# A change to a kernel

A Trainium2 kernel in raw Bass for eight cores. Each change is traced through the code before it is run; then its result is given, and at the end why.

## The inputs

From the reference program:

~~~python
kernel_name = 'mk_sandwich_d1_jaxref_1024_5518d8'
def setup_inputs(seed: int = 0):
    np.random.seed(seed)
    _w = jnp.asarray
    def _L0_attn_setup():
        import jax, jax.numpy as jnp
        from jax import lax
        import numpy as np
        D_MODEL = 1024
        D_STATE = 16
        D_CONV = 4
        EXPAND = 2
        D_INNER = EXPAND * D_MODEL
        B, L = (2, 2048)
        key = jax.random.key(seed)
        ks = jax.random.split(key, 8)
        s = 0.02
        x = jax.random.normal(ks[0], (B, L, D_MODEL), dtype=jnp.float32)
        in_proj_w = jax.random.normal(ks[1], (D_MODEL, 2 * D_INNER), dtype=jnp.float32) * s
        conv_w = jax.random.normal(ks[2], (D_INNER, 1, D_CONV), dtype=jnp.float32) * 0.2
        conv_b = jax.random.normal(ks[3], (D_INNER,), dtype=jnp.float32) * 0.02
        x_proj_w = jax.random.normal(ks[4], (D_INNER, 2 * D_STATE + 1), dtype=jnp.float32) * s
        dt_w = jax.random.normal(ks[5], (D_INNER,), dtype=jnp.float32) * 0.1
        dt_b = jnp.full((D_INNER,), -2.0, dtype=jnp.float32)
        A_log = jnp.log(jnp.broadcast_to(jnp.arange(1, D_STATE + 1, dtype=jnp.float32), (D_INNER, D_STATE)))
        Dp = jnp.ones((D_INNER,), dtype=jnp.float32)
        out_proj_w = jax.random.normal(ks[6], (D_INNER, D_MODEL), dtype=jnp.float32) * s
        return {'x': x, 'in_proj_w': in_proj_w, 'conv_w': conv_w, 'conv_b': conv_b, 'x_proj_w': x_proj_w, 'dt_w': dt_w, 'dt_b': dt_b, 'A_log': A_log, 'D': Dp, 'out_proj_w': out_proj_w}
    _L0_attn_in = _L0_attn_setup()
    def _L0_ffn_setup():
        import jax, jax.numpy as jnp
        import numpy as np
        B, L, D = (2, 2048, 1024)
        E = 15
        H = D * 1
        K = 3
        T = 1.0
        key = jax.random.key(seed)
        ks = jax.random.split(key, 12)
        s = 0.02
        return {'x': jax.random.normal(ks[0], (B, L, D), dtype=jnp.float32), 'router_W': jax.random.normal(ks[1], (D, E), dtype=jnp.float32) * s, 'router_b': jnp.zeros((E,), dtype=jnp.float32), 'sW1': jax.random.normal(ks[2], (D, H), dtype=jnp.float32) * s, 'sb1': jnp.zeros((H,), dtype=jnp.float32), 'sW2': jax.random.normal(ks[3], (H, D), dtype=jnp.float32) * s, 'sb2': jnp.zeros((D,), dtype=jnp.float32), 'eW1': jax.random.normal(ks[4], (E, D, H), dtype=jnp.float32) * s, 'eb1': jnp.zeros((E, H), dtype=jnp.float32), 'eW2': jax.random.normal(ks[5], (E, H, D), dtype=jnp.float32) * s, 'eb2': jnp.zeros((E, D), dtype=jnp.float32)}
    _L0_ffn_in = _L0_ffn_setup()
    _d = {
        "L0_attn_x": _L0_attn_in["x"],
        "L0_attn_in_proj_w": _L0_attn_in["in_proj_w"],
        "L0_attn_conv_w": _L0_attn_in["conv_w"],
        "L0_attn_conv_b": _L0_attn_in["conv_b"],
        "L0_attn_x_proj_w": _L0_attn_in["x_proj_w"],
        "L0_attn_dt_w": _L0_attn_in["dt_w"],
        "L0_attn_dt_b": _L0_attn_in["dt_b"],
        "L0_attn_A_log": _L0_attn_in["A_log"],
        "L0_attn_D": _L0_attn_in["D"],
        "L0_attn_out_proj_w": _L0_attn_in["out_proj_w"],
        "L0_ffn_router_W": _L0_ffn_in["router_W"],
        "L0_ffn_router_b": _L0_ffn_in["router_b"],
        "L0_ffn_sW1": _L0_ffn_in["sW1"],
        "L0_ffn_sb1": _L0_ffn_in["sb1"],
        "L0_ffn_sW2": _L0_ffn_in["sW2"],
        "L0_ffn_sb2": _L0_ffn_in["sb2"],
        "L0_ffn_eW1": _L0_ffn_in["eW1"],
        "L0_ffn_eb1": _L0_ffn_in["eb1"],
        "L0_ffn_eW2": _L0_ffn_in["eW2"],
        "L0_ffn_eb2": _L0_ffn_in["eb2"],
    }
    _x0 = _d["L0_attn_x"]
    _d["L0_attn_x"] = jax.random.normal(jax.random.fold_in(jax.random.key(seed), 1), (8, 2048, 1024), dtype=_x0.dtype)
    del _x0
    return _d
~~~

## The kernel

This version passes the check below. Parts that the changes do not touch are left out, as marked.

~~~python
import contextlib
import numpy as np
import concourse.bass as bass
import concourse.mybir as mybir
from concourse.bass_utils import run_bass_kernel_spmd
F32 = mybir.dt.float32
F16 = mybir.dt.float16
BF16 = mybir.dt.bfloat16
I32 = mybir.dt.int32
U32 = mybir.dt.uint32
AL = mybir.AluOpType
ACT = mybir.ActivationFunctionType
AX = mybir.AxisListType
D = 1024
DI = 2048
L = 2048
# ... lines 17 to 19 left out
T = 512
NQ = L // T
NB = L // 128
EPS = 1e-5
XR = 20
# ... lines 25 to 30 left out
LAST = 256
KC = {}
NCW = 0
# ... lines 34 to 42 left out
    def put(self, engine, step, *task):
        engine.setdefault(step, []).append(task)
        self.end = max(self.end, step + 1)
class Unit:
    def __init__(self, half, expert, part, buf, lead):
        self.half, self.expert, self.part, self.buf, self.lead = half, expert, part, buf, lead
        self.routed = expert < NE
        self.at = {}
def make_units():
    out, pieces = [], []
    def run(members, slots):
        first = len(out)
        for n, (half, expert, part, buf) in enumerate(members):
            out.append(Unit(half, expert, part, buf, n > 0))
        todo = [("mT", first, a) for a in range(2) if out[first].routed]
        for i in range(first, len(out)):
            more = i + 1 < len(out) and out[i + 1].routed
            todo += [("w1", i, c) for c in range(4)]
            todo += [("mT", i + 1, 0)] if more else []
            todo += [("w2", i, 0, 0), ("w2", i, 0, 1)]
            todo += [("mT", i + 1, 1)] if more else []
            todo += [("w2", i, 1, 0), ("w2", i, 1, 1)]
        for t in todo:
            step = next(slots)
            out[t[1]].at[(t[0],) + t[2:]] = step
            pieces.append((step, t))
        return step + 1
    def each(start, *counts):
        n = 0
        while True:
            step = start + n
            for _ in range(counts[n % len(counts)] if step < LAST + 9 else 1):
# ... lines 75 to 83 stand in the diff
    s = run([(0, 12, 0, 1)], each(max(s, LAST + 9), 1))
    s = run([(1, 15, 2, 2)], each(s, 1))
    s = run([(1, 15, 3, 2), (0, 13, 0, 0), (0, 14, 0, 1)], each(s, 1))
    run([(1, e, 0, (0, 2, 1, 3)[e % 4]) for e in range(NE)], each(s, 1))
    return out, pieces
UNITS, PIECES = make_units()
END1 = PIECES[-1][0]
def before(i):
    for k in range(i - 1, -1, -1):
        if UNITS[k].buf == UNITS[i].buf:
# ... lines 94 to 97 left out
def shared(n):
    return [i for i, u in enumerate(UNITS) if not u.routed and 4 * u.half + u.part == n][0]
# ... lines 100 to 111 left out
def make_plan():
    p = Plan()
    for tb in range(4):
# ... lines 115 to 119 left out
    for g in range(NG + 1):
        if g < NG:
            p.put(p.pe, -1, "xin", 0, g)
            p.put(p.act, -1, "ev_xin", 0, g)
# ... lines 124 to 148 stand in the diff
                p.put(p.act, t + 2, "ev_logit", q - 1, tb)
        if q == NQ:
            for tb in range(4):
                t = o + 2 + 2 * tb
                for half in range(2):
                    p.put(p.pe, t - 1 + half, "op", q - 1, half, tb)
                    p.put(p.act, t + half, "ev_op", q - 1, half, tb)
                p.put(p.dve, t, "st2", q - 1, tb)
                p.put(p.act, t + 2, "norm2", q - 1, tb)
                p.put(p.dve, t + 1, "x2", q - 1, tb)
                f = UNITS[S14].at[("w1", 0)]
# ... lines 160 to 163 left out
                p.put(p.act, n + 2, "ev_logit", q - 1, tb)
            for tb in range(4):
# ... lines 166 to 189 stand in the diff
                p.put(p.pe, o + 58 + g, "zin", q + 1, g)
                p.put(p.act, o + 59 + g, "ev_zin", q + 1, g)
            p.put(p.act, o + 62, "siluz", q + 1, 0)
        if q in (2, 4):
            h = q // 2 - 1
            a = UNITS[shared(2 * q - 2)].at[("w1", 3)] + (5 if q == 2 else 6)
            b, c, d = (a + 3, a + 5, a + 6) if q == 2 else (a + 6, a + 8, a + 9)
            p.put(p.dve, a, "r_max", h)
# ... lines 198 to 217 left out
    for i, u in enumerate(UNITS):
        if loads(i) and early(i):
            k = before(i)
            for m in range(2):
                for piece in range(2):
                    at = 64 + 9 if k < 0 else UNITS[k].at[("w1", 2 * piece + 1) if m == 0 else ("w2", piece, 1)] + 1
# ... lines 224 to 251 left out
        self.xt, self.xl = [], []
        for tb in range(4):
# ... lines 254 to 273 left out
def build_program():
# ... lines 275 to 282 left out
    x_in = din("x", (L, D))
    w_in = din("w_in", (8, 128, 4096))
    w_out = din("w_out", (2, 2, 128, 4096))
    pk_c = din("pk_c", (128, NCW))
# ... lines 287 to 293 left out
    e_b2 = din("e_b2", (16, D))
# ... lines 295 to 300 left out
    scr_dt = dscr("scr_dt", (NQ, T), F32)
# ... lines 302 to 307 left out
    with st:
# ... lines 309 to 314 left out
        kc = sb("kc", (128, NCW))
# ... lines 316 to 342 left out
        ds = sb("ds", (128, 4 * T))
# ... lines 344 to 350 left out
        bch = sb("bch", (32, T), F16)
        xt = sb("xt", (128, 2, D))
        xl = sb("xl", (128, 2, D), BF16)
# ... lines 354 to 356 left out
        mv2 = sb("mv2", (128, 4, 8))
        mv3 = sb("mv3", (128, 2, 4))
# ... lines 359 to 399 left out
        bcd = dte
        bcs = xr[0:16, XR - 4:XR, :].rearrange("p a n -> p (a n)").bitcast(F32)
# ... lines 402 to 406 left out
        d_c, d_f, d_m = sem("d_c"), sem("d_f"), sem("d_m")
        d_xt, d_w, d_dg, d_dd = sems("d_xt", 2), sems("d_w", 2), sems("d_dg", 2), sems("d_dd", 2)
        d_ws, d_wf, d_wx, d_wxs = sems("d_ws", 2), sems("d_wf", 2), sems("d_wx", 4), sem("d_wxs")
        d_dgs = sems("d_dgs", 6)
        d_bcs, d_dtr = sem("d_bcs"), sem("d_dtr")
        d_br, d_cr = sems("d_br", 4), sems("d_cr", 4)
        d_wo, d_ce, d_wo3, d_b1, d_cw = sem("d_wo"), sems("d_ce", 2), sems("d_wo3", 2), sem("d_b1"), sem("d_cw")
# ... lines 414 to 421 left out
        v_x2, v_out, v_chain = sem("v_x2"), sem("v_out"), sem("v_chain")
# ... lines 423 to 426 left out
        a_chain, a_fev, a_tev, a_cev = sem("a_chain"), sem("a_fev"), sem("a_tev"), sem("a_cev")
        a_n1, a_n2, a_n3, a_n4 = sem("a_n1"), sem("a_n2"), sem("a_n3"), sem("a_n4")
        a_sx, a_sz = sem("a_sx"), sem("a_sz")
        a_dt, a_a, a_rex, a_relu, a_bc = sem("a_dt"), sem("a_a"), sem("a_rex"), sem("a_relu"), sem("a_bc")
# ... lines 431 to 435 left out
            return w[:, piece * 4096:(piece + 1) * 4096]
        def diag0(g):
# ... lines 438 to 447 stand in the diff
            if q < NQ - 1:
                return xgu[:, tb, :]
            return xlnT[:, 2 * tb:2 * tb + 2, :].rearrange("p a n -> p (a n)")
# ... lines 451 to 453 left out
        def xc(h, b):
            if h == 0:
                return ds[:, (b % 2) * D:(b % 2 + 1) * D]
# ... lines 457 to 463 left out
        def fbk(task):
            return FB[od.f[task] % 2]
        XT_IX = {key: n for n, key in enumerate(od.xt)}
        XL_IX = {key: n for n, key in enumerate(od.xl)}
# ... lines 468 to 478 left out
        def u_read(i):
            return 4 * min(3, UNITS[i].at[("mT", 0)] // 64)
        LOAD_IX, RT_IX, count, n_rt = {}, {}, {}, 0
        for i, u in enumerate(UNITS):
# ... lines 483 to 487 left out
        def e_done(i, m, piece):
            return (d_ep if early(i) else d_e[UNITS[i].buf])[2 * m + piece]
        LAST_F = max(n for task, n in od.f.items())
# ... lines 491 to 497 stand in the diff
                    else:
                        sy.wait_ge(d_x2s[n % 2], X2_VAL[od.xt[n - 2]])
                        if pk == "l2":
                            sy.wait_ge(a_n3, 4 * pa + pb + 1)
                blk = 4 * a + b
                src = x_in[blk * 128:(blk + 1) * 128, :]
                sy.dma_start(xt[:, n % 2, :], src).then_inc(d_xt[n % 2], 16)
# ... lines 505 to 520 left out
            def load_dg(n):
                q, g = n // 16 + 1, n % 16
                if n >= 2:
                    sy.wait_ge(p_f, od.f[("conv", (n - 2) // 16 + 1, (n - 2) % 16)] + 1)
                sy.wait_ge(d_dgs[g % 6], 16 * (g // 6 + 1))
                sy.dma_start(dg[:, n % 2, :], scr_dg[g][:, 0:512]).then_inc(d_dg[n % 2], 16)
            def load_dd(s_):
                if s_ >= 2:
                    sy.wait_ge(p_y, 4 * (s_ - 2) + 1)
                sy.wait_ge(d_dgs[s_ % 16 % 6], 16 * (s_ % 16 // 6 + 1))
# ... lines 531 to 539 stand in the diff
                sy.dma_start(dtr[:], scr_dt[q:q + 1, :].partition_broadcast(128)).then_inc(d_dtr, 16)
            def load_b(q, j):
                if q >= 1:
# ... lines 543 to 552 left out
            def store_x2(q, tb):
                n = XT_IX[("l2", q, tb)]
                sy.wait_ge(v_x2, 4 * q + tb + 1)
                blk = 4 * q + tb
                sy.dma_start(scr_x2[blk * 128:(blk + 1) * 128, :], xt[:, n % 2, :]).then_inc(d_x2s[n % 2], 16)
            def store_x3(q, tb):
                n = XL_IX[("l2", q, tb)]
                sy.wait_ge(a_n3, 4 * q + tb + 1)
                blk = 4 * (q % 2) + tb
                sy.dma_start(scr_x3[q // 2][blk * 128:(blk + 1) * 128, :], xl[:, n % 2, :]).then_inc(d_x3s[n % 2], 16)
            def load_o3(u):
# ... lines 564 to 567 left out
                sy.dma_start(w_o3[:, u, :], scr_out[1, u]).then_inc(d_wo3[u], 16)
            def load_e(i, m, piece):
# ... lines 570 to 579 left out
                else:
                    sy.wait_ge(p_y, LAST)
                    sy.wait_ge(p_f, od.f[("op", NQ - 1, 1, 3)] + 1)
# ... lines 583 to 592 left out
            def load_xc(h, b):
                for slot in range(2):
                    sy.wait_ge(d_x2s[slot], X2_VAL[last_of(od.xt, slot, 2 * h + 1)])
# ... lines 596 to 609 left out
            def load_cg(h, b):
# ... lines 611 to 615 left out
                done = 1 + max(i for i, u in enumerate(UNITS) if u.half == h)
# ... lines 617 to 620 left out
                sy.dma_start(cg(h, b), scr_y[h].rearrange("(t k) n -> t (k n)", k=4)[128 * b:128 * (b + 1), :]
                             ).then_inc(d_xc[b], 16)
            def store_out(h, b):
# ... lines 624 to 637 stand in the diff
                sy.dma_start(scr_dg[g], diag0(g)).then_inc(d_dgs[g % 6], 16)
                if g % 4 == 3:
                    sy.wait_ge(d_wx[g // 4], 16)
                    sy.dma_start(scr_in[g // 4], w_first[:, g // 4, :]).then_inc(d_wxs, 16)
            n_xt, n_unit, n_dg, n_dd = 4, 0, 0, 0
            while n_dd < 2:
                load_dd(n_dd)
                n_dd += 1
            store_bc(0)
# ... lines 647 to 653 stand in the diff
                sy.wait_ge(d_wf[n], 16)
                sy.dma_start(scr_in[od.units[n][2]], wr[:, n, :]).then_inc(d_ws[n], 16)
            n_unit = 2
            for step in range(0, plan.end):
                s_, j_ = step // 4, step % 4
                q_, r_ = step // 64, step % 64
                if step < LAST:
                    if j_ == 0:
                        while n_dd < min(64, s_ + 2):
                            load_dd(n_dd)
                            n_dd += 1
                while n_unit < len(od.units):
# ... lines 666 to 670 left out
                        sy.wait_ge(d_wf[n_unit % 2], 16 * (n_unit // 2 + 1))
                        sy.dma_start(scr_in[u[2]], wr[:, n_unit % 2, :]).then_inc(d_ws[n_unit % 2], 16)
# ... lines 673 to 679 stand in the diff
                    store_bc(q_ + 1)
                if step < LAST - 4 and r_ >= 60:
                    load_b(q_ + 1, r_ - 60)
                if step < LAST - 4 and r_ >= 61:
                    load_c(q_ + 1, r_ - 61)
                if 1 <= q_ < NQ and r_ == 0:
                    load_c(q_, 3)
                if 1 <= q_ < NQ:
# ... lines 688 to 702 stand in the diff
                    load_o3(step > LAST - 32)
                if step in (LAST - 2, LAST - 1):
                    load_xt(n_xt)
                    n_xt += 1
                if step > LAST and step - LAST in (5, 7, 9, 11):
                    tb = (step - LAST - 5) // 2
                    store_x2(NQ - 1, tb)
                    if tb < 2:
                        load_xt(n_xt)
                        n_xt += 1
                    if tb < 2:
                        store_x3(NQ - 1, tb)
# ... lines 715 to 730 left out
        def pool_prog(g):
# ... lines 732 to 736 left out
            def gather(i, a):
# ... lines 738 to 741 left out
                g.wait_ge(v_x2, u_read(i))
                for slot in range(2):
                    g.wait_ge(d_x3s[slot], X3_VAL[last_of(od.xl, slot, 2 * x.half + 1)])
# ... lines 745 to 770 left out
            def store_y(i, rw):
                x = UNITS[i]
                g.wait_ge(a_cev, 4 * i + 2 + rw + 1)
                if x.routed:
                    g.indirect_dma_start(scr_y[x.half], bass.IndirectOffsetOnAxis(sinfo[:, x.half, 2 * x.expert + rw, 2:3], 0),
                                         ysc[:, rw, :], None, bounds_check=bound, oob_is_err=False
                                         ).then_inc(d_ys[rw], 16)
                else:
                    row = 256 * x.part + 128 * rw
                    g.dma_start(scr_y[x.half].rearrange("(t k) n -> t k n", k=4)[row:row + 128, 3, :],
# ... lines 781 to 790 stand in the diff
            n_cast, n_first = 0, 2
            for step in range(0, plan.end):
# ... lines 793 to 815 left out
        def dve_prog(v):
            cnt = [0]
            def chain(inst):
                inst.then_inc(v_chain, 1)
                cnt[0] += 1
                v.wait_ge(v_chain, cnt[0])
            def stats(src, mv, done):
                v.bn_stats(bst[:, 0, :], src[:, 0:512])
                chain(v.bn_stats(bst[:, 1, :], src[:, 512:1024]))
                chain(v.bn_aggr(mv[:, 0:2], bst[:]))
                v.tensor_scalar(mv[:, 2:3], mv[:, 0:1], -1.0, None, AL.mult).then_inc(done, 1)
            def st2(q, tb):
                v.wait_ge(a_fev, od.f[("op", q, 1, tb)] + 1)
                stats(usl(q, tb), mv2[:, tb, :], v_s2)
            def x2(q, tb):
# ... lines 831 to 836 stand in the diff
                    v.wait_ge(v_x2, n + 1)
                    if tb == 0:
                        v.wait_ge(a_n3, n - 1)
                    elif tb >= 2:
                        v.wait_ge(a_n3, n - 1)
                    stats(xt[:, x_n % 2, :], mv3[:, n % 2, :], v_s3)
            def st4(h, b):
# ... lines 844 to 847 left out
                chain(v.bn_stats(bst[:, 1, :], ps[1][:]))
                chain(v.bn_aggr(mv4[:, n % 2, 0:2], bst[:]))
                v.tensor_scalar(mv4[:, n % 2, 2:3], mv4[:, n % 2, 0:1], -1.0, None, AL.mult).then_inc(v_s4, 1)
            def fin(h, b):
                n = 8 * h + b
                v.wait_ge(a_n4, n + 1)
                for dh in range(2):
                    out = xc(h, b)[:, dh * 512:(dh + 1) * 512]
                    inst = v.scalar_tensor_tensor(out, banks(h, b)[dh][:], mv4[:, n % 2, 3:4], out, AL.mult, AL.add)
# ... lines 857 to 863 left out
            def r_top(h):
# ... lines 865 to 875 left out
                for k in range(3):
                    inst = v.tensor_tensor(oh[:, k], k_ioe.unsqueeze(1).broadcast_to((128, HB, NE)),
# ... lines 878 to 886 left out
            def r_slot(h):
# ... lines 888 to 891 left out
                chain(v.tensor_scalar(slm[:], rank, CAP - 0.5, 8192.0, AL.is_gt, AL.mult))
                chain(v.tensor_add(sls[:], rank, k_ios.unsqueeze(1).broadcast_to((128, HB, NE))))
                chain(v.tensor_max(slm[:], slm[:], sls[:]))
                for k in range(3):
                    chain(v.tensor_mul(sls[:], oh[:, k], slm[:]))
                    chain(v.reduce_sum(slf[:, k, :], sls[:], AX.X))
                v.tensor_tensor(sli[:, h], slf[:], k_over.rearrange("p (k b) -> p k b", k=3), AL.min)
# ... lines 899 to 901 left out
                chain(v.reduce_max(big[:, h:h + 1], rkc[0:1, 128:128 + NE], AX.X))
                if h == 1:
# ... lines 904 to 910 stand in the diff
                v.tensor_copy(info[:, :, :, 2], k_whr[:, 1]).then_inc(k_inf, 1)
                v.memset(av[:, :, :, 0:2], 0.0)
                v.memset(bv[:, :, :, 0:2], 0.0)
                for g in range(NG):
                    if g >= 6:
                        v.wait_ge(d_dgs[g % 6], 16 * (g // 6))
                        v.wait_ge(p_f, od.f[("conv", 0, g - 6)] + 1)
                    for k in range(4):
                        v.tensor_scalar(diag0(g)[:, k * 128:(k + 1) * 128], k_eyh, k_conv_w[:, g, k:k + 1], None, AL.mult)
                    v.tensor_scalar(diag0(g)[:, 512:640], k_eyh, k_d[:, g:g + 1], None, AL.mult).then_inc(k_dia, 1)
            def dbx(step):
                s_, j = step // 4, step % 4
                q, g = s_ // 16, s_ % 16
                if j == 0:
                    v.wait_ge(a_dt, s_ + 1)
                    v.wait_ge(a_sx, 4 * q + g // 4 + 1)
# ... lines 927 to 933 left out
            def scans(step):
# ... lines 935 to 939 left out
                v.tensor_tensor_scan(hv[:].rearrange("p n t -> p (n t)"),
                                     av[:, step % 2].rearrange("p n t -> p (n t)"),
                                     bv[:, step % 2].rearrange("p n t -> p (n t)"), 0.0,
                                     AL.mult, AL.add).then_inc(v_scan, 1)
# ... lines 944 to 984 left out
        def act_prog(s):
            cnt = [0]
            def chain(inst):
                inst.then_inc(a_chain, 1)
                cnt[0] += 1
                s.wait_ge(a_chain, cnt[0])
            def rstd(mv, scale=1.0):
                chain(s.activation(mv[:, 3:4], mv[:, 1:2], ACT.Ln, bias=EPS, scale=scale))
                chain(s.activation(mv[:, 3:4], mv[:, 3:4], ACT.Exp, scale=-0.5))
                chain(s.activation(mv[:, 2:3], mv[:, 3:4], ACT.Identity, scale=mv[:, 2:3]))
            def wait_f(task):
                s.wait_ge(p_f, od.f[task] + 1)
            def stats(src, mv, junk):
                chain(s.activation(junk, src, ACT.Identity, accum_out=mv[:, 0:1]))
                chain(s.activation(mv[:, 2:3], mv[:, 0:1], ACT.Identity, scale=-1.0 / D))
                chain(s.activation(junk, src, ACT.Square, bias=mv[:, 2:3], accum_out=mv[:, 1:2]))
                rstd(mv, 1.0 / D)
            def norm1(q, tb):
                n = 4 * q + tb
# ... lines 1004 to 1018 stand in the diff
                    if pk == "l1":
                        s.wait_ge(p_f, od.f[("lnT", pq, ptb)] + 1)
                    else:
                        s.wait_ge(p_f, od.f[("x3T", pq, ptb)] + 1)
                        s.wait_ge(d_x3s[l_n % 2], X3_VAL[od.xl[l_n - 2]])
            def norm2(q, tb):
                n = 4 * q + tb
                x_n = XT_IX[("l2", q, tb)]
                mv = mv2[:, tb, :]
# ... lines 1028 to 1045 stand in the diff
                x_n, l_n = XT_IX[("l2", q, tb)], XL_IX[("l2", q, tb)]
                mv = mv3[:, n % 2, :]
                s.wait_ge(v_x2, n + 1)
                wait_xl(l_n)
                if q == NQ - 1:
# ... lines 1051 to 1057 stand in the diff
                n = 8 * h + b
                mv = mv4[:, n % 2, :]
                s.wait_ge(v_s4, n + 1)
                rstd(mv)
                s.wait_ge(d_xc[b], 48 * h + 32)
                s.activation(xc(h, b), xc(h, b), ACT.Identity, bias=mv[:, 2:3]).then_inc(a_n4, 1)
            def ev_lnT(q, tb):
                wait_f(("lnT", q, tb))
                s.copy(xlnT[:, :, tb * 128:(tb + 1) * 128],
                       fbk(("lnT", q, tb))[:].bitcast(BF16).rearrange("p (k n) -> p k n", k=8)).then_inc(a_fev, 1)
            def ev_xin(q, g):
                n = 16 * q + g
                if n >= 2:
                    s.wait_ge(p_f, od.f[("conv", (n - 2) // 16, (n - 2) % 16)] + 1)
# ... lines 1072 to 1074 left out
                wait_f(("xin", q, g))
                s.copy(carry[:, g, 0:3], fbk(("xin", q, g))[:, T - 3:T])
                s.copy(upre[:, n % 2, 3:T + 3], fbk(("xin", q, g))[:]).then_inc(a_fev, 1)
            def ev_conv(q, g):
                wait_f(("conv", q, g))
# ... lines 1080 to 1083 left out
                s.activation(xr[:, xs(q, g), :], fbk(("conv", q, g))[:], ACT.Identity,
                             bias=k_conv_b[:, g:g + 1]).then_inc(a_fev, 1)
            def silux(q, b):
                s.wait_ge(a_fev, od.f[("conv", q, 4 * b + 3)] + 1)
                sl = xs(q, 4 * b)
                s.activation(xr[:, sl:sl + 4, :], xr[:, sl:sl + 4, :], ACT.Silu).then_inc(a_sx, 1)
            def ev_zin(q, g):
                wait_f(("zin", q, g))
# ... lines 1092 to 1094 left out
                s.copy(zr[:, xs(q, g), :], fbk(("zin", q, g))[:]).then_inc(a_fev, 1)
            def siluz(q, b):
                s.wait_ge(a_fev, od.f[("zin", q, 4 * b + 3)] + 1)
                sl = xs(q, 4 * b)
                s.activation(zr[:, sl:sl + 4, :], zr[:, sl:sl + 4, :], ACT.Silu).then_inc(a_sz, 1)
            def ev_xproj(q):
# ... lines 1101 to 1108 stand in the diff
                if half == 0 and tb == 0:
                    if q < NQ - 1:
                        last = [i for i, u in enumerate(UNITS) if u.at[("w1", 3)] < od.step[task]]
                        if last:
                            s.wait_ge(p_w1, 4 * (last[-1] + 1))
                    else:
                        s.wait_ge(a_fev, od.f[("zin", q, NG - 1)] + 1)
                dst = usl(q, tb)[:, half * 512:(half + 1) * 512]
# ... lines 1117 to 1123 stand in the diff
                wait_f(task)
                n = 2 * q + tb // 2
                if n >= 1:
                    pq, ptb = (q, 1) if tb >= 2 else (q - 1, 3)
                    s.wait_ge(p_t, od.t[("logit", pq, ptb)] + 1)
                    s.wait_ge(p_w1, 4 * shared(n - 1) + 4)
                s.copy(x3t[:, :, (tb % 2) * 128:(tb % 2 + 1) * 128],
                       fbk(task)[:].bitcast(BF16).rearrange("p (k n) -> p k n", k=8)).then_inc(a_fev, 1)
            def ev_logit(q, tb):
# ... lines 1133 to 1135 left out
                s.copy(lg[:, 4 * (q % 2) + tb, :], TBK[:, 0:NE]).then_inc(a_tev, 1)
# ... lines 1137 to 1139 left out
            def ev_rank(h):
# ... lines 1141 to 1143 left out
                s.copy(rkc[:].rearrange("p (b e) -> p b e", e=16)[:, :, 0:NE],
                       TBK[:, 0:144].rearrange("p (b e) -> p b e", e=16)[:, :, 0:NE]).then_inc(a_tev, 1)
            def ev_cwT(h):
                wait_f(("cwT", h))
                s.copy(cT(h), fbk(("cwT", h))[0:16, :].bitcast(BF16).rearrange("p (b n) -> p b n", b=HB)
                       ).then_inc(a_fev, 1)
            def ev_mT(i, a):
# ... lines 1151 to 1153 left out
                s.wait_ge(v_x2, u_read(i))
                s.copy(xgT[:, :, a * 128:(a + 1) * 128],
# ... lines 1156 to 1162 stand in the diff
                    inst = s.activation(hT[:, hb, :], AB[c % 2][:, (hb % 2) * 256:(hb % 2 + 1) * 256], ACT.Relu,
                                        bias=b1[:, UNITS[i].expert, hb:hb + 1])
                inst.then_inc(a_relu, 1)
            def ev_w2(i, dh, rw):
                x = UNITS[i]
                if dh == 0 and i >= 1:
                    s.wait_ge(d_ys[rw], 16 * i)
                if x.routed:
                    s.wait_ge(d_si, 16 * (x.half + 1))
                s.wait_ge(p_c, 4 * i + 2 * dh + rw + 1)
                scale = sinfo[:, x.half, 2 * x.expert + rw, 1:2].bitcast(F32) if x.routed else 1.0
                s.activation(ysc[:, rw, dh * 512:(dh + 1) * 512], CB[rw][:], ACT.Identity, scale=scale).then_inc(a_cev, 1)
            def dtexp(step):
                s_, j = step // 4, step % 4
                q, g = s_ // 16, s_ % 16
                if j == 0:
# ... lines 1179 to 1183 left out
                    if g == NG - 1 and q < NQ - 1:
                        s.wait_ge(d_bcs, 32 * (q + 2))
                    chain(s.activation(dte[:], dtr[:], ACT.Exp, scale=k_dtw[:, g:g + 1], bias=k_dtb[:, g:g + 1]))
                    s.activation(dtv[:, s_ % 2, :], dte[:], ACT.Ln, bias=1.0).then_inc(a_dt, 1)
# ... lines 1188 to 1190 left out
                if q >= 1:
                    s.wait_ge(v_hcp, step - 63)
                    chain(s.copy(bv[:, step % 2, :, 1], h_last[:, g, 4 * j:4 * j + 4]))
                for n in range(4):
                    inst = s.activation(av[:, step % 2, n, 2:T + 2], dtv[:, s_ % 2, :], ACT.Exp,
                                        scale=k_a[:, g, 4 * j + n:4 * j + n + 1])
# ... lines 1197 to 1204 stand in the diff
                s.copy(k_rb[:], k_rbf).then_inc(k_cpy, 1)
                s.wait_ge(k_rdy, 1)
                s.activation(k_a, k_a, ACT.Identity, scale=-1.0).then_inc(k_neg, 1)
                s.wait_ge(k_neg, 1)
            s.wait_ge(d_c, 16)
# ... lines 1210 to 1257 left out
        def pe_prog(t):
            def f_free(task):
                f = od.f[task]
                if f >= 2:
                    t.wait_ge(a_fev, f - 1)
# ... lines 1263 to 1282 left out
            def proj(task, q, mg, m):
                ps = f_free(task)
                if q == 0 and mg < 4:
                    t.wait_ge(d_wx[mg], 16)
# ... lines 1287 to 1290 left out
                t.wait_ge(a_fev, od.f[("lnT", q, 3)] + 1)
# ... lines 1292 to 1294 left out
            def conv(q, g):
                n = 16 * q + g
                ps = f_free(("conv", q, g))
# ... lines 1298 to 1303 left out
                t.wait_ge(a_fev, od.f[("xin", q, g)] + 1)
                for k in range(4):
                    inst = t.matmul(ps[:], w[:, k * 128:(k + 1) * 128], upre[:, n % 2, k:k + T],
                                    start=(k == 0), stop=(k == 3))
# ... lines 1308 to 1325 stand in the diff
                t.wait_ge(v_yf, 16 * q + 16)
                for g in range(NG):
# ... lines 1328 to 1330 left out
            def x3T(q, tb):
                ps = f_free(("x3T", q, tb))
                n = XL_IX[("l2", q, tb)]
                t.wait_ge(a_n3, 4 * q + tb + 1)
                for k in range(8):
                    inst = t.transpose(ps[:].bitcast(BF16)[:, k * 128:(k + 1) * 128],
                                       xl[:, n % 2, k * 128:(k + 1) * 128], k_eye)
                inst.then_inc(p_f, 1)
            def logit(q, tb):
                t_free(("logit", q, tb))
                t.wait_ge(a_fev, od.f[("x3T", q, tb)] + 1)
# ... lines 1342 to 1379 left out
            def w1(i, c):
# ... lines 1381 to 1385 left out
                elif c == 0:
                    n = 4 * x.half + x.part
                    t.wait_ge(a_fev, od.f[("x3T", n // 2, 2 * (n % 2) + 1)] + 1)
# ... lines 1389 to 1412 left out
            def comb(h, b):
                ps = banks(h, b)
                if h == 0:
                    if b == 0:
                        t.wait_ge(a_fev, LAST_F + 1)
                    else:
                        t.wait_ge(v_out, b)
                elif b < 3:
                    if ps is FB:
                        t.wait_ge(v_out, 8)
                    elif ps is CB:
                        t.wait_ge(a_cev, 4 * len(UNITS))
                    else:
                        t.wait_ge(a_relu, 4 * len(UNITS))
# ... lines 1427 to 1429 left out
                t.wait_ge(a_fev, od.f[("cwT", h)] + 1)
# ... lines 1431 to 1476 left out
        def slow_sp(sy):
# ... lines 1478 to 1480 left out
            with sy.If_ne(flag, 0):
                for q in range(NQ):
# ... lines 1483 to 1499 left out
                    for tb in range(4):
# ... lines 1501 to 1503 left out
                        sy.dma_start(xt[:, 0, :], scr_x2[128 * n:128 * (n + 1), :]).then_inc(z_xc, 16)
                        sy.wait_ge(z_f, n + 1)
                        sy.dma_start(out_t[128 * n:128 * (n + 1), :], xt[:, 0, :]).then_inc(z_out, 16)
# ... lines 1507 to 1548 left out
        def slow_act(s):
# ... lines 1550 to 1552 left out
            with s.If_ne(flag, 0):
                for q in range(NQ):
# ... lines 1555 to 1560 left out
                    for e in range(16):
# ... lines 1562 to 1564 left out
                        for hb in range(8):
                            s.wait_ge(z_h, 8 * n + hb + 1)
                            s.activation(z_hT[:, hb, :], AB[hb % 2][:], ACT.Relu, bias=b1[:, e, hb:hb + 1]).then_inc(z_r, 1)
                    for tb in range(4):
                        n = 4 * q + tb
                        s.wait_ge(z_s, n + 1)
                        for out, src, func, scale, bias in (
# ... lines 1572 to 1574 left out
                            s.activation(out, src, func, scale=scale, bias=bias).then_inc(z_q, 1)
# ... lines 1576 to 1578 left out
                        s.activation(xt[:, 0, :], xt[:, 0, :], ACT.Identity, bias=mv4[:, 0, 2:3]).then_inc(z_n, 1)
        z_q, zq = sem("z_q"), [0]
        z_v, zv = sem("z_v"), [0]
        def slow_dve(v):
# ... lines 1583 to 1589 left out
            with v.If_ne(flag, 0):
                for q in range(NQ):
                    v.wait_ge(z_cw, 16 * (q // 2 + 1))
                    for e in range(16):
                        for tb in range(4):
                            for dh in range(2):
# ... lines 1596 to 1601 left out
                                if e == 0:
                                    v.tensor_scalar(acc, CB[dh][:], cw, None, AL.mult).then_inc(z_a, 1)
                                else:
                                    v.scalar_tensor_tensor(acc, CB[dh][:], cw, acc, AL.mult, AL.add).then_inc(z_a, 1)
                    v.wait_ge(z_a, 128 * (q + 1))
                    for tb in range(4):
# ... lines 1608 to 1614 left out
                        v.tensor_scalar(mv4[:, 0, 2:3], mv4[:, 0, 0:1], -1.0, None, AL.mult).then_inc(z_s, 1)
                        v.wait_ge(z_n, n + 1)
                        v.scalar_tensor_tensor(xt[:, 0, :], z_acc[:, tb, :], mv4[:, 0, 3:4], xt[:, 0, :],
                                               AL.mult, AL.add).then_inc(z_f, 1)
# ... lines 1619 to 1621 left out
        for i, u in enumerate(UNITS):
            if loads(i) and not early(i):
                k = before(i)
                op_end = od.step[("op", NQ - 1, 1, 3)] + 1
                for m in range(2):
                    for piece in range(2):
                        if k >= 0:
                            at = UNITS[k].at[("w1", 2 * piece + 1) if m == 0 else ("w2", piece, 1)] + 1
                        elif u.buf == 1:
                            at = LAST + 1
                        else:
                            at = op_end if (u.buf, m) != (3, 1) else comb_steps()[(0, 7)] + 1
# ... lines 1634 to 1636 left out
        for tb in range(2, 4):
# ... lines 1638 to 1670 left out
    for name, (at, n) in KC.items():
# ... lines 1672 to 1715 left out
~~~

## The check

Each version is built for the chip and then run in the instruction-level simulator with its race detector on. The run must end, and the outputs must be finite and agree with the reference within bounds. A version can fail by a data race, a semaphore race, a deadlock, NaN or inf, wrong values, a read of memory that it has not written, or a refusal by the build. The simulator fills memory that was never written with NaN and refuses most reads of bytes that still belong to an earlier tile.

## Change 1, to the kernel above

~~~diff
--- before.py
+++ after.py
@@ -75,9 +75,9 @@
                 yield step
             n = n + 1 if not LAST - 1 <= step < LAST + 8 else LAST + 9 - start
     for q in range(2):
-        run([(0, 15, 2 * q, 0)], each(64 * q + 77, 1))
-        run([(0, 15, 2 * q + 1, 0)], each(64 * q + 85, 1))
-    run([(0, e, 0, 0) for e in range(2)], each(128 + 37, 1))
+        run([(0, 15, 2 * q, 0)], each(64 * q + 82, 2))
+        run([(0, 15, 2 * q + 1, 0)], each(64 * q + 90, 1))
+    run([(0, e, 0, 0) for e in range(2)], each(128 + 43, 1))
     run([(1, 15, 0, 0)], each(192 + 13, 2))
     run([(1, 15, 1, 0)], each(192 + 17, 2))
     s = run([(0, e, 0, 0) for e in range(2, 12)], each(192 + 21, 2, 2, 3))
@@ -124,25 +124,27 @@
         if g >= 1:
             p.put(p.pe, -1, "conv", 0, g - 1)
             p.put(p.act, -1, "ev_conv", 0, g - 1)
-            if g % 4 == 0:
-                p.put(p.act, -1, "silux", 0, g // 4 - 1)
+    for b in range(4):
+        p.put(p.act, -1, "silux", 0, b)
     p.put(p.pe, -1, "xproj", 0)
     p.put(p.act, -1, "ev_xproj", 0)
     for g in range(4):
         p.put(p.pe, -1, "zin", 0, g)
         p.put(p.act, -1, "ev_zin", 0, g)
-    p.put(p.act, 1, "siluz", 0, 0)
+    p.put(p.act, -1, "siluz", 0, 0)
     for q in range(NQ + 1):
         o = q * 64
         if 1 <= q < NQ:
             for i in range(8):
-                p.put(p.pe, o + 1 + i, "op", q - 1, i // 4, i % 4)
-                p.put(p.act, o + 2 + i, "ev_op", q - 1, i // 4, i % 4)
+                n = o + 1 + i if q == NQ - 1 or i < 4 else o + 3 + i
+                p.put(p.pe, n, "op", q - 1, i // 4, i % 4)
+                p.put(p.act, n + 1, "ev_op", q - 1, i // 4, i % 4)
             for tb in range(4):
-                t = o + 11 + tb if tb < 2 else UNITS[shared(2 * q - 2)].at[("w1", 3)] + tb - 1
-                p.put(p.act, o + 8 + tb, "norm2", q - 1, tb)
-                p.put(p.dve, o + 9 + tb, "x2", q - 1, tb)
-                p.put(p.act, o + 10 + tb, "norm3", q - 1, tb)
+                n = o + 8 + tb if q == NQ - 1 else o + 11 + tb + 3 * (tb // 2)
+                t = n + 3 + 2 * (q < NQ - 1) if tb < 2 else UNITS[shared(2 * q - 2)].at[("w1", 3)] + tb - 1
+                p.put(p.act, n, "norm2", q - 1, tb)
+                p.put(p.dve, n + 1 + (q < NQ - 1), "x2", q - 1, tb)
+                p.put(p.act, n + 2 + (q < NQ - 1), "norm3", q - 1, tb)
                 p.put(p.pe, t, "x3T", q - 1, tb)
                 p.put(p.act, t + 1, "ev_x3T", q - 1, tb)
                 p.put(p.pe, t + 1, "logit", q - 1, tb)
@@ -166,24 +168,25 @@
                 p.put(p.act, o + 5 + 2 * tb if tb < 2 else f + tb - 3, "norm3", q - 1, tb)
         if q < NQ:
             for i in range(12):
-                n = o + 9 + i // 2 if q < NQ - 1 else o + 9 + i % 4 + 15 * (i // 4)
+                n = o + (13 if q else 9) + i // 2 if q < NQ - 1 else o + 9 + i % 4 + 15 * (i // 4)
                 p.put(p.pe, n, "zin", q, 4 + i)
                 p.put(p.act, n + 1, "ev_zin", q, 4 + i)
             for b in range(1, 4):
                 p.put(p.act, o + 2 + 14 * b if q < NQ - 1 else o + 15 * b, "siluz", q, b)
         if q + 1 < NQ:
             for tb in range(4):
-                n = o + 16 + (3 * tb + 1) // 2
+                n = o + (22 if q else 16) + (3 * tb + 1) // 2
                 p.put(p.act, n, "norm1", q + 1, tb)
                 p.put(p.pe, n + 1, "lnT", q + 1, tb)
                 p.put(p.act, n + 2, "ev_lnT", q + 1, tb)
             for g in range(NG):
-                p.put(p.pe, o + 23 + 2 * g, "xin", q + 1, g)
-                p.put(p.act, o + 24 + 2 * g, "ev_xin", q + 1, g)
-                p.put(p.pe, o + 25 + 2 * g, "conv", q + 1, g)
-                p.put(p.act, o + 26 + 2 * g, "ev_conv", q + 1, g)
+                n = o + 30 + 3 * g // 2 if q else o + 23 + 2 * g
+                p.put(p.pe, n, "xin", q + 1, g)
+                p.put(p.act, n + 1, "ev_xin", q + 1, g)
+                p.put(p.pe, n + 2, "conv", q + 1, g)
+                p.put(p.act, n + 3, "ev_conv", q + 1, g)
                 if g % 4 == 3:
-                    p.put(p.act, o + 26 + 2 * g, "silux", q + 1, g // 4)
+                    p.put(p.act, n + 3, "silux", q + 1, g // 4)
             p.put(p.pe, o + 57, "xproj", q + 1)
             p.put(p.act, o + 58, "ev_xproj", q + 1)
             for g in range(4):
@@ -438,10 +441,6 @@
             return zr[:, 8:16, :].rearrange("p a n -> p (a n)")[:, (g % 6) * 640:(g % 6 + 1) * 640]
         def xs(q, g):
             return (16 * q + g) % XR
-        def xrow(n):
-            if 2 <= n < 4:
-                return ds[:, (n - 2) * D:(n - 1) * D]
-            return xt[:, n % 2, :]
         def xg(a):
             return xgu[:, a, :]
         def usl(q, tb):
@@ -491,7 +490,7 @@
         def sp_prog(sy):
             def load_xt(n):
                 kind, a, b = od.xt[n]
-                if n >= 4:
+                if n >= 2:
                     pk, pa, pb = od.xt[n - 2]
                     if pk == "l1":
                         sy.wait_ge(a_n1, 4 * pa + pb + 1)
@@ -531,9 +530,9 @@
                 sy.dma_start(dd[:, s_ % 2, :], scr_dg[s_ % 16][:, 512:640]).then_inc(d_dd[s_ % 2], 16)
             def store_bc(q):
                 sy.wait_ge(a_bc, q + 1)
-                sy.dma_start(scr_dt[q:q + 1, :], bcd[32:33, :]).then_inc(d_bcs, 16)
                 sy.wait_ge(a_fev, od.f[("xproj", q)] + 1)
                 sy.dma_start(scr_bc[q], bch[:]).then_inc(d_bcs, 16)
+                sy.dma_start(scr_dt[q:q + 1, :], bcd[32:33, :]).then_inc(d_bcs, 16)
                 sy.wait_ge(d_bcs, 32 * (q + 1))
                 if q >= 1:
                     sy.wait_ge(a_dt, 16 * q)
@@ -624,14 +623,14 @@
                 blk = 8 * h + b
                 sy.wait_ge(v_out, blk + 1)
                 sy.dma_start(out_t[blk * 128:(blk + 1) * 128, :], xc(h, b)).then_inc(d_xc[b], 16)
-            sy.dma_start(kc[:], pk_c).then_inc(d_c, 16)
             load_xt(0)
             load_xt(1)
+            sy.dma_start(kc[:], pk_c).then_inc(d_c, 16)
             sy.dma_start(km[:], pk_m).then_inc(d_m, 16)
-            for n in range(2, 4):
-                sy.dma_start(xrow(n), x_in[n * 128:(n + 1) * 128, :]).then_inc(d_wo3[n - 2], 16)
             sy.dma_start(k_fst, pk_f).then_inc(d_f, 16)
-            sy.dma_start(bcs, e_b2).then_inc(d_b1, 16)
+            load_xt(2)
+            load_xt(3)
+            sy.dma_start(bcs, e_b2).then_inc(d_f, 16)
             sy.dma_start(b1[:].rearrange("p e n -> p (e n)"), e_b1).then_inc(d_b1, 16)
             for g in range(NG):
                 sy.wait_ge(k_dia, g + 1)
@@ -647,7 +646,7 @@
             for j in range(4):
                 load_b(0, j)
                 load_c(0, j)
-            sy.wait_ge(d_f, 16)
+            sy.wait_ge(d_f, 32)
             for h in range(2):
                 sy.dma_start(scr_si[h][0:NRT * 128, :].rearrange("(p n) c -> p (n c)", p=128), k_zero).then_inc(d_zi, 16)
             for n in range(2):
@@ -673,7 +672,7 @@
                     else:
                         load_unit(n_unit)
                     n_unit += 1
-                while n_dg < 48 and n_dg // 16 == q_ and r_ >= 20 + 2 * (n_dg % 16):
+                while n_dg < 48 and n_dg // 16 == q_ and r_ >= (26 + 3 * (n_dg % 16) // 2 if q_ else 20 + 2 * (n_dg % 16)):
                     load_dg(n_dg)
                     n_dg += 1
                 if q_ < NQ - 1 and r_ == 59:
@@ -688,15 +687,17 @@
                     if r_ in (3, 4):
                         load_xt(n_xt)
                         n_xt += 1
-                    if 10 <= r_ < 14:
-                        store_x2(q_ - 1, r_ - 10)
-                        if r_ < 12:
-                            load_xt(n_xt)
-                            n_xt += 1
-                    if 11 <= r_ < 15:
-                        store_x3(q_ - 1, r_ - 11)
+                    for tb in range(4):
+                        at = 10 + tb if q_ == NQ - 1 else 14 + tb + 3 * (tb // 2)
+                        if r_ == at:
+                            store_x2(q_ - 1, tb)
+                            if tb < 2:
+                                load_xt(n_xt)
+                                n_xt += 1
+                        if r_ == at + 1:
+                            store_x3(q_ - 1, tb)
                 if q_ + 1 < NQ:
-                    if r_ in (13, 14, 17, 19):
+                    if r_ in ((21, 22, 23, 25) if q_ else (13, 14, 17, 19)):
                         load_xt(n_xt)
                         n_xt += 1
                 if step in (LAST - 64 + 17, LAST - 64 + 50):
@@ -781,10 +782,6 @@
                                 ysc[:, rw, :]).then_inc(d_ys[rw], 16)
             bound = g.to_reg(4 * (L // 2) - 1)
             for mg in range(4):
-                if mg == 1:
-                    for n in range(2):
-                        g.wait_ge(d_xt[n], 16)
-                        g.wait_ge(d_wo3[n], 16)
                 g.dma_start(w_first[:, mg, :], w_in[mg]).then_inc(d_wx[mg], 16)
             for n in range(2):
                 g.dma_start(wr[:, n, :], w_in[od.units[n][2]]).then_inc(d_wf[n], 16)
@@ -831,6 +828,12 @@
                 n = 4 * q + tb
                 x_n = XT_IX[("l2", q, tb)]
                 v.wait_ge(a_n2, n + 1)
+                if q < NQ - 1:
+                    if n >= 2:
+                        v.wait_ge(a_n3, n - 1)
+                    v.scalar_tensor_tensor(xt[:, x_n % 2, :], usl(q, tb), mv2[:, tb, 3:4], xt[:, x_n % 2, :],
+                                           AL.mult, AL.add, accum_out=mv3[:, n % 2, 0:1]).then_inc(v_x2, 1)
+                    return
                 v.scalar_tensor_tensor(xt[:, x_n % 2, :], usl(q, tb), mv2[:, tb, 3:4], xt[:, x_n % 2, :],
                                        AL.mult, AL.add).then_inc(v_x2, 1)
                 if q == NQ - 1:
@@ -904,7 +907,7 @@
                     chain(v.tensor_max(big[:, 1:2], big[:, 0:1], big[:, 1:2]))
                 v.tensor_scalar(some[:, h:h + 1], big[:, h:h + 1], CAP + 0.5, None, AL.is_gt).then_inc(v_some, 1)
             def diags():
-                v.wait_ge(d_f, 16)
+                v.wait_ge(d_f, 32)
                 v.wait_ge(d_m, 16)
                 v.memset(carry[:], 0.0)
                 v.tensor_copy(info[:, :, :, 0], k_whr[:, 0])
@@ -1004,15 +1007,10 @@
                 x_n, l_n = XT_IX[("l1", q, tb)], XL_IX[("l1", q, tb)]
                 mv = mv1[:, n % 2, :]
                 wait_xl(l_n)
-                wait_xt(x_n)
-                stats(xrow(x_n), mv, xl[:, l_n % 2, :])
-                s.activation(xl[:, l_n % 2, :], xrow(x_n), ACT.Identity,
+                s.wait_ge(d_xt[x_n % 2], 16 * (x_n // 2 + 1))
+                stats(xt[:, x_n % 2, :], mv, xl[:, l_n % 2, :])
+                s.activation(xl[:, l_n % 2, :], xt[:, x_n % 2, :], ACT.Identity,
                              scale=mv[:, 3:4], bias=mv[:, 2:3]).then_inc(a_n1, 1)
-            def wait_xt(x_n):
-                if 2 <= x_n < 4:
-                    s.wait_ge(d_wo3[x_n - 2], 16)
-                else:
-                    s.wait_ge(d_xt[x_n % 2], 16 * (1 if x_n < 2 else x_n // 2))
             def wait_xl(l_n):
                 if l_n >= 2:
                     pk, pq, ptb = od.xl[l_n - 2]
@@ -1028,18 +1026,16 @@
                 if q == NQ - 1:
                     s.wait_ge(v_s2, tb + 1)
                     rstd(mv)
-                    wait_xt(x_n)
+                    s.wait_ge(d_xt[x_n % 2], 16 * (x_n // 2 + 1))
                     s.activation(xt[:, x_n % 2, :], xt[:, x_n % 2, :], ACT.Identity, bias=mv[:, 2:3]).then_inc(a_n2, 1)
                     return
-                chain(s.activation(mv[:, 0:1], mv[:, 4:5], ACT.Identity, bias=mv[:, 5:6]))
-                chain(s.activation(mv[:, 2:3], mv[:, 0:1], ACT.Identity, scale=-1.0 / D))
+                chain(s.activation(mv[:, 0:1], mv[:, 4:5], ACT.Identity, scale=-1.0 / D))
+                chain(s.activation(mv[:, 2:3], mv[:, 5:6], ACT.Identity, scale=-1.0 / D, bias=mv[:, 0:1]))
                 chain(s.activation(mv[:, 0:1], mv[:, 2:3], ACT.Square))
-                chain(s.activation(mv[:, 1:2], mv[:, 6:7], ACT.Identity, bias=mv[:, 7:8]))
-                chain(s.activation(mv[:, 1:2], mv[:, 1:2], ACT.Identity, scale=1.0 / D))
-                chain(s.activation(mv[:, 0:1], mv[:, 0:1], ACT.Identity, scale=-1.0, bias=mv[:, 1:2]))
-                chain(s.copy(mv[:, 1:2], mv[:, 0:1]))
+                chain(s.activation(mv[:, 0:1], mv[:, 0:1], ACT.Identity, scale=-1.0, bias=mv[:, 6:7]))
+                chain(s.activation(mv[:, 1:2], mv[:, 0:1], ACT.Identity, bias=mv[:, 7:8]))
                 rstd(mv)
-                wait_xt(x_n)
+                s.wait_ge(d_xt[x_n % 2], 16 * (x_n // 2 + 1))
                 s.activation(xt[:, x_n % 2, :], xt[:, x_n % 2, :], ACT.Identity, bias=mv[:, 2:3]).then_inc(a_n2, 1)
             def norm3(q, tb):
                 n = 4 * q + tb
@@ -1051,7 +1047,10 @@
                     s.wait_ge(v_s3, tb + 1)
                     rstd(mv)
                 else:
-                    stats(xt[:, x_n % 2, :], mv, xl[:, l_n % 2, :])
+                    chain(s.activation(mv[:, 2:3], mv[:, 0:1], ACT.Identity, scale=-1.0 / D))
+                    chain(s.activation(xl[:, l_n % 2, :], xt[:, x_n % 2, :], ACT.Square, bias=mv[:, 2:3],
+                                       accum_out=mv[:, 1:2]))
+                    rstd(mv, 1.0 / D)
                 s.activation(xl[:, l_n % 2, :], xt[:, x_n % 2, :], ACT.Identity,
                              scale=mv[:, 3:4], bias=mv[:, 2:3]).then_inc(a_n3, 1)
             def norm4(h, b):
@@ -1101,8 +1100,8 @@
                 wait_f(("xproj", q))
                 if q >= 1:
                     s.wait_ge(d_bcs, 32 * q)
-                s.copy(bcd[32:33, :], fbk(("xproj", q))[32:33, :]).then_inc(a_bc, 1)
-                s.copy(bch[:], fbk(("xproj", q))[0:32, :]).then_inc(a_fev, 1)
+                s.copy(bch[:], fbk(("xproj", q))[0:32, :]).then_inc(a_bc, 1)
+                s.copy(bcd[32:33, :], fbk(("xproj", q))[32:33, :]).then_inc(a_fev, 1)
             def ev_op(q, half, tb):
                 task = ("op", q, half, tb)
                 wait_f(task)
@@ -1117,7 +1116,7 @@
                 if q == NQ - 1:
                     s.copy(dst, fbk(task)[:]).then_inc(a_fev, 1)
                     return
-                chain(s.activation(dst, fbk(task)[:], ACT.Square, accum_out=mv2[:, tb, 6 + half:7 + half]))
+                chain(s.activation(dst, fbk(task)[:], ACT.Square, scale=1.0 / 32, accum_out=mv2[:, tb, 6 + half:7 + half]))
                 s.activation(dst, fbk(task)[:], ACT.Identity, accum_out=mv2[:, tb, 4 + half:5 + half]).then_inc(a_fev, 1)
             def ev_x3T(q, tb):
                 task = ("x3T", q, tb)
@@ -1156,7 +1155,7 @@
                        TBK[:].bitcast(BF16).rearrange("p (k n) -> p k n", k=8)).then_inc(a_tev, 1)
             def relu(i, c):
                 if i == 0 and c == 0:
-                    s.wait_ge(d_b1, 32)
+                    s.wait_ge(d_b1, 16)
                 s.wait_ge(p_w1, 4 * i + c + 1)
                 s.wait_ge(p_c, 4 * i)
                 for hb in (2 * c, 2 * c + 1):
@@ -1197,8 +1196,7 @@
                 inst.then_inc(a_a, 1)
             def consts():
                 s.activation(k_a, k_a, ACT.Exp).then_inc(k_rdy, 1)
-                s.wait_ge(d_f, 16)
-                s.wait_ge(d_b1, 32)
+                s.wait_ge(d_f, 32)
                 s.copy(k_b2[:], bcs)
                 s.copy(k_xp[:], k_xpf)
                 s.copy(k_rw[:], k_rwf)
@@ -1308,18 +1306,17 @@
                 inst.then_inc(p_f, 1)
             def xproj(q):
                 ps = f_free(("xproj", q))
+                t.wait_ge(a_sx, 4 * q + 4)
                 if q == 0:
                     t.wait_ge(k_cpy, 1)
                 for g in range(NG):
-                    if g % 4 == 0:
-                        t.wait_ge(a_sx, 4 * q + g // 4 + 1)
                     inst = t.matmul(ps[0:33, :], k_xp[:, g, :], xr[:, xs(q, g), :], start=(g == 0), stop=(g == NG - 1))
                 inst.then_inc(p_f, 1)
             def op(q, half, tb):
                 ps = f_free(("op", q, half, tb))
                 if q == NQ - 1 and half == 1:
                     for u in range(2):
-                        t.wait_ge(d_wo3[u], 32)
+                        t.wait_ge(d_wo3[u], 16)
                     w = [w_o3[:, u, :].rearrange("p (g n) -> p g n", g=8) for u in range(2)]
                 else:
                     w = [unit(("o", q, half, u)).rearrange("p (g n) -> p g n", g=8) for u in range(2)]
~~~

### Trace

1. Hunks in order.
   - Unit starts become 64q+82 (two pieces per step), 64q+90 and 171.
   - `silux(0,b)` stays at step -1 but goes behind the conv loop, and `siluz(0,0)` goes to step -1.
   - For q=1,2 the op, norm2, x2, norm3, x3T, zin, norm1, xin and conv steps move. q=3 keeps its steps.
   - `xrow` is removed, so rows 2 and 3 go through `xt`/`d_xt`, not `ds`/`d_wo3`.
   - `load_xt` waits from n>=2. `store_bc` reorders its DMAs.
   - `kc` is loaded after two rows, and `bcs` now counts on `d_f`.
   - The SP step conditions for dg, x2, x3 and xt move. Pool loses four waits.
   - DVE `x2` gives a row sum into `mv3`. norm2 and norm3 arithmetic is shortened.
   - `ev_xproj` swaps its copies. The Square in `ev_op` is scaled by 1/32.
   - The waits on `d_b1`, `d_wo3` and `a_sx` are adjusted.

2. Semaphore totals. `d_xt[0]` gets rows 0, 2, 4, so row x_n is load number x_n//2+1. Row 2 waits 32 and row 5 waits 48 on slot 1. This matches `16 * (x_n // 2 + 1)`. `d_wo3[u]` now has only `load_o3`, and `op` waits 16. `d_b1` has only `e_b1`, and `relu` waits 16. `d_f` has `k_fst` and `bcs`. The three printed waiters (SP, `diags`, `consts`) all wait 32, the full sum, so partial DMA increments of either cannot satisfy them.

3. Does the start deadlock? SP now issues rows 0 and 1, kc, km and k_fst, then `load_xt(2)` waits `a_n1 >= 1` and `load_xt(3)` waits 2, and only then bcs is issued. ACT waits `d_c` 16, which is already issued. norm1(0,0) needs only `d_xt[0]`>=16. norm1(0,1) likewise, and norm1(0,2) needs row 2. The danger is `consts()` running before norm1, since it waits `d_f` 32. Its call site is left out, so this stays open. Its printed consumer, `k_cpy` in `xproj`, does not need it that early.

4. Slot reuse at the start: row 2 overwrites `xt[:,0]` after `a_n1`>=1, which is on the last read by norm1(0,0). Row 3 does the same with 2. Pool's removed waits guarded only `w_first` traffic order. Pool reads neither `xt` nor `ds` there.

5. Does `xproj` at step -1 hang? PE waits `a_sx` 4. ACT has all 16 ev_conv in its list, then four silux, then ev_xproj. The convs precede xproj on PE, so ACT reaches silux 3. `siluz(0,0)` comes after the four ev_zin.

6. q=1 (o=64), op path. PE op halves are at o+1..4 and o+7..10, evictions at o+2..5 and o+8..11. norm2 is at o+11, 12, 16, 17, x2 at 13, 14, 18, 19, and norm3 at 14, 15, 19, 20. Row loads for tb0 and tb1 are at r 3, 4. SP r=14 stores x2(0), then load tb2 waits its store and `a_n3`, met at ACT 14 and needed at 16. tb3 loads at 15. Stores of tb2 and tb3 come at 19 and 20. The l1 rows load at 21, 22, and at 23, 25, the latter two after norm1 at 22 and 24. Nothing is needed before it is issued.

7. `xl` slots: norm3 tb2 at 19 needs x3T tb0 (PE 16) and store_x3 (SP 15). tb3 at 20 needs 17 and 16. norm1 at 22 needs x3T tb2, at `("w1",3)`+1. The unit starts at 82 with two pieces a step, so w1 c3 is at 83=o+19, and x3T tb2 and tb3 are at 20 and 21. store_x3 is at 20 and 21. norm1 tb1 at 24 is later than both.

8. w1 of shared unit 0 at PE o+18 needs ev_x3T(0,1), ACT o+18, fed by PE o+17. The second unit at o+26 needs ev_x3T(0,3) at o+22. ev_x3T tb2 at o+21 waits w1 of unit 0, finished at o+19, and logit tb1 at PE 18. No cycle.

9. FB order: every printed eviction after step -1 is one step after its PE task (at step -1 both share the step), and all are put in the same order. At PE 33, conv 1 then xin 2. At ACT 34, ev_conv 1 then ev_xin 2. So `a_fev` counts still match `od.f`. ev_xin 2 at 34 waits conv 0 from PE 32.

10. Could `load_dg` block SP fatally? For g=2 it runs at r=29 and waits conv 0 at PE 32. For g=6, r=35 waits conv 4 at PE 38, which needs xin 4's weight unit. The last, g=15, is at r=48 and waits conv 13 at PE 51. SP lags by three steps. dd loads run up to s_+1 before the block: at S=4k+3, dd k+1 is already loaded, enough for PE step 4k+6. Weight units are handled earlier in the same SP step, but their triggers are left out. The slot for xin 4..7 frees after zin ends at o+18, so there is ample room.

11. Buffers: zin 4.. moves to o+13..18, after the last op at o+10. siluz 1 at o+16 needs ev_zin 7 at o+15. ev_conv g=15 at o+55 replaces the `xr` slot of g=11, consumed around o+47. The guarding wait is left out.

12. Experts 0 and 1 take 20 slots, 171..190, before op(2) at 193. w1 c3 of the later one is at 186, covered by the `p_w1` wait in ev_op. Gather waits `v_x2` 8, and x2(1,3) is at 147. Routing starts at 147+5=152, and ev_logit(1,3) is at 151.

13. DVE `x2`: the accumulator goes to `mv3[:, n%2, 0:1]`, the old reader is norm3(n-2), and the wait is `a_n3 >= n-1`. For x2(2) this is norm3(0), at ACT o+14 against DVE o+18. For q=3's predecessor, norm3 is at o+10 and x2 at o+11. norm3 reads column 0 after `v_x2 >= n+1`. At n=13 `stats` writes slot 1, last used by norm3(11), which precedes norm2(3,1) on ACT's strict FIFO, and `a_n2` 14 is waited. The Trainium skill does not say how the accumulator of this op combines. With `AL.add` last, a sum of outputs is the plain reading.

14. Values in norm2: mv0=-s0/D, mv2=-s1/D+mv0=-mean, mv0=mean². The scale 1/32 makes Square sum to Σx²/1024, so mv6+mv7-mean² is the variance. `rstd(mv)` then has scale 1. norm3: mv2=-sum/D, Square with that bias sums the deviations, and `rstd(mv, 1.0/D)` is right. Each step is chained.

15. `ev_xproj`: both copies precede the `a_fev` increment in FIFO order. `store_bc` waits `a_bc` and `a_fev` before both DMAs, then the full `d_bcs`. The next eviction waits 32q.

16. Weighing: no printed line gives a fault. The riskiest new access is the row sum in `mv3`, closed by `v.wait_ge(a_n3, n - 1)` and `s.wait_ge(v_x2, n + 1)`. What remains open is the call site of `consts()` (a deadlock if before norm1) and any unseen `d_f` waiter. The forecast is a pass.

Verdict before the run: it passes the check (chance of passing: 77 in 100).

### Result

The version passed the check. It also gave the right result on a Trainium2 chip.

## Why change 1 passed

A near version deadlocked:

~~~text
DeadlockException: Deadlock detected!
simulate(): machine quiescent with 5 timeline(s) still parked — deadlock:
  Core 0: ACT waits for PE, PE waits for ACT.
  The program has branches, so an instruction said to be still to come may never run.
  Core 0: ACT is stuck at I-3867 (EventSemaphore, just before kernel.py:1002): p_f (Sem220) is 116 and must be >= 118. PE I-16893 (Matmult, kernel.py:1279) would add 1, but comes 8 instructions after I-16885, where PE is stuck; 145 more instructions would add to it.
[cut]
~~~

From that version to this one (the hunks that bear on the fault; 3 others are left out):

~~~diff
--- before.py
+++ after.py
@@ -76,6 +76,6 @@
             n = n + 1 if not LAST - 1 <= step < LAST + 8 else LAST + 9 - start
     for q in range(2):
-        run([(0, 15, 2 * q, 0)], each(64 * q + 83, 1))
-        run([(0, 15, 2 * q + 1, 0)], each(64 * q + 91, 1))
+        run([(0, 15, 2 * q, 0)], each(64 * q + 82, 2))
+        run([(0, 15, 2 * q + 1, 0)], each(64 * q + 90, 1))
     run([(0, e, 0, 0) for e in range(2)], each(128 + 43, 1))
     run([(1, 15, 0, 0)], each(192 + 13, 2))
@@ -176,11 +176,10 @@
         if q + 1 < NQ:
             for tb in range(4):
-                n = o + (21 if q else 16) + (3 * tb + 1) // 2
+                n = o + (22 if q else 16) + (3 * tb + 1) // 2
                 p.put(p.act, n, "norm1", q + 1, tb)
                 p.put(p.pe, n + 1, "lnT", q + 1, tb)
                 p.put(p.act, n + 2, "ev_lnT", q + 1, tb)
-            late = q > 0
             for g in range(NG):
-                n = o + 29 + 5 * g // 3 if late else o + 23 + 2 * g
+                n = o + 30 + 3 * g // 2 if q else o + 23 + 2 * g
                 p.put(p.pe, n, "xin", q + 1, g)
                 p.put(p.act, n + 1, "ev_xin", q + 1, g)
~~~

The tightest place is the `xl` slot handover in windows q=1 and 2. norm1(q+1,0) reuses the slot of x3T(q-1,2), so ACT runs `s.wait_ge(p_f, od.f[("x3T", pq, ptb)] + 1)`. Here `each(64 * q + 82, 2)` puts w1 chunk 3 at o+19 and x3T tb2 at o+20. norm1 follows at ACT o+22 and lnT at PE o+23.

The near version ran one piece per step from 64q+83. Chunk 3 fell at o+22 and x3T tb2 at o+23, while norm1 stood at o+21 and lnT at o+22. PE, in program order, met lnT first. lnT needs norm1, and norm1 needed the x3T behind lnT.

The message fits by count. Step -1 gives 41 bank tasks, the rest of window 0 gives 53 (94). Eight op, two x3T and twelve zin make 116. lnT(2,0) is the 117th and x3T(0,2) the 118th, hence "is 116 and must be >= 118". I-16893 is likely the last transpose of lnT. The deciding rule comes from the code: an in-order engine must issue the task another engine waits for before any task that needs that engine's next result.

The trace in hindsight. The forecast was right. Step 7 decided it: x3T tb2 and tb3 at o+20 and o+21, the norm1 pair at o+22 and o+24, which recounts correctly and is exactly the spacing the near version lacked. Step 3 left the call site of `consts()` open; the pass settles that it does not block norm1, and that no unseen `d_f` wait breaks. Step 10's weight unit triggers and step 11's `xr` guard rested on left-out lines, and step 13 took the accumulator as a sum of outputs. The simulator pass supports all three, and the chip's right result agrees for the accumulator.

To carry over. When a static schedule of in-order engines is shifted, recompute for each reused slot the step of the releasing task and of the next task on that engine that needs the waiter; the release must come first.
